# A change to a kernel

A Trainium2 kernel in raw Bass. Each change is traced through the code before it is run; then its result is given, and at the end why.

## The inputs

From the reference program:

~~~python
kernel_name = 'mk_recurrent_d2_jaxref_r8_1f1211'
~~~

The reference program's inputs, by name, type and shape:

~~~text
L0_attn_x: float32 [16, 256, 128]
L0_attn_Wq: float32 [128, 1024]
L0_attn_Wk: float32 [128, 1024]
L0_attn_Wv: float32 [128, 1024]
L0_attn_Wo: float32 [1024, 128]
L0_attn_bo: float32 [128]
L0_ffn_router_DE: float32 [128, 8]
L0_ffn_w1_eDF: float32 [8, 128, 352]
L0_ffn_w3_eDF: float32 [8, 128, 352]
L0_ffn_w2_eFD: float32 [8, 352, 128]
L0_ffn_ws1_DF: float32 [128, 352]
L0_ffn_ws3_DF: float32 [128, 352]
L0_ffn_ws2_FD: float32 [352, 128]
L1_attn_Wq: float32 [128, 128]
L1_attn_bq: float32 [128]
L1_attn_Wk: float32 [128, 128]
L1_attn_bk: float32 [128]
L1_attn_Wv: float32 [128, 128]
L1_attn_bv: float32 [128]
L1_attn_Wo: float32 [128, 128]
L1_attn_bo: float32 [128]
L1_ffn_wqkv: float32 [2, 128, 1536]
L1_ffn_q_scale: float32 [2, 64]
L1_ffn_k_scale: float32 [2, 64]
L1_ffn_wo: float32 [2, 512, 128]
L1_ffn_ln_g: float32 [2, 128]
L1_ffn_ln_b: float32 [2, 128]
L1_ffn_w1: float32 [2, 128, 682]
L1_ffn_b1: float32 [2, 682]
L1_ffn_w2: float32 [2, 341, 128]
L1_ffn_b2: float32 [2, 128]
~~~

## The kernel

This version passes the check below. Parts that the changes do not touch are left out, as marked.

~~~python
import concourse.bass as bass
from concourse import mybir
from contextlib import ExitStack
FP32 = mybir.dt.float32
INT32 = mybir.dt.int32
UINT32 = mybir.dt.uint32
ALU = mybir.AluOpType
ACT = mybir.ActivationFunctionType
AX = mybir.AxisListType
P = 128
TILES = 4
SEQ = 256
NSEQ = 16
BLOCKS = NSEQ * SEQ // (TILES * P)
ALL = BLOCKS * TILES
TOK = TILES * P
HD = 64
H2 = HD // 2
INNER0 = 1024
HEADS1 = 8
INNER1 = HEADS1 * HD
QKV1 = 3 * INNER1
EXPERTS, FF = 8, 352
FCHUNKS = [(0, 128), (128, 128), (256, 96)]
SLOTS = ALL + EXPERTS
SLOT_PAIRS = SLOTS // 2
WROW = 9 * P
WRING = 6
GLU = 341
GCHUNKS = [(0, 114), (114, 114), (228, 113)]
LH, LD = 16, 8
LE = LD + 1
LCHUNKS = [(0, 6), (6, 5), (11, 5)]
# ... lines 34 to 39 stand in the diff
class Common:
    pass
class Ring:
    def __init__(self, full, done, depth):
        self.full_sem, self.done_sem, self.depth, self.at = full, done, depth, {}
        self.order, self.lane, self.count = [], {}, {}
    def add(self, name, lane=0):
        self.at[name] = len(self.at)
        self.order.append(name)
        before = sum(1 for x in self.count if self.lane[x] == lane)
        self.lane[name], self.count[name] = lane, before + 1
    def full(self, *name):
        return self.at[name] + 1
    def done(self, *name):
        return self.count[name]
    def before(self, *name):
        k = self.at[name] - self.depth
        return (self.lane[self.order[k]], self.count[self.order[k]]) if k >= 0 else (0, 0)
    def free(self, *name):
        return self.before(*name)[1]
    def slot(self, *name):
        return self.at[name] % self.depth
class Chain:
    def __init__(self, eng, sem):
        self.eng, self.sem, self.k = eng, sem, 0
    def __call__(self, ins):
        ins.then_inc(self.sem, 1)
        self.k += 1
        self.eng.wait_ge(self.sem, self.k)
class Step:
    def __init__(self, kind, b, part, i, s, n):
        self.kind, self.b, self.part, self.i, self.s, self.n = kind, b, part, i, s, n
        self.pair = n // 2
USES = {
    "xnT": {"mm": 1}, "v": {"mm": 4}, "wo": {"s": 1}, "ffn": {"s": 1, "pt": 1}, "down0": {"s": 1},
    "xT": {"mm": 1}, "qkv": {"mm": 3}, "lin": {"mm": 1}, "cum": {"mm": 1}, "oT": {"mm": 1}, "s1": {"s": 1},
    "shift": {"mm": 1}, "yT": {"mm": 1}, "glu": {"mm": 3, "s": 3}, "down1": {"s": 1}, "hT": {"mm": 1},
    "eT": {"mm": 1}, "eg": {"s": 2, "pt": 2}, "ed": {"mm": 1},
}
class Plan:
    def __init__(self):
        self.ticks, self.side = [], {}
        self.first, self.end = {}, {}
        self.todo0 = [(0, b, half, i) for b in range(BLOCKS) for half in range(2) for i in range(PAIRS)]
        self.lay_out()
    def steps(self, kind, b, part, i):
        n = sum(1 for x in self.ticks if x)
        self.first[(kind, b, part, i)] = len(self.ticks)
        for s in range(2):
            self.ticks.append(Step(kind, b, part, i, s, n + s))
        self.end[(kind, b, part, i)] = len(self.ticks) - 1
    def fill(self, ticks, pauses):
        start = len(self.ticks)
        while len(self.ticks) - start < ticks:
            at = len(self.ticks) - start
            if at in pauses or at + 1 in pauses or at + 2 > ticks or not self.todo0:
# ... lines 96 to 102 left out
    def qkv_stages(self, at, b, l):
        for t in range(TILES):
            self.put(at + t, "qkv", b, l, t)
        for t in range(TILES):
            self.put(at + t + 1, "mix", b, l, t)
            if t == TILES - 1:
                self.put(at + TILES, "rr", b, l)
            self.put(at + t + 1, "rot", b, l, t)
        self.put(at + TILES + 1, "kn", b, l)
# ... lines 112 to 114 left out
    def lay_out(self):
# ... lines 116 to 131 left out
        self.last = len(self.ticks)
        self.produce = {}
        for key, tick in self.first.items():
            st = self.ticks[tick]
            early = self.first[(*key[:3], 0)] + st.i if st.kind else tick
# ... lines 137 to 150 left out
        for b in range(BLOCKS):
            for l in range(LAYERS):
                w = self.end[(1, b, l, PAIRS - 1)] + 4
# ... lines 154 to 175 left out
            for t, at in enumerate((-1, 0, 6, 7)):
                self.put(l0 + at, "kv", b, t)
# ... lines 178 to 184 left out
        for b in range(BLOCKS):
# ... lines 186 to 194 left out
            for half in range(2):
                self.put(self.end[(0, b, half, PAIRS - 1)] + 4, "wo", 0, b, half)
            c = max(self.end[(0, b, 1, PAIRS - 1)] + 4, e_end + 3)
# ... lines 198 to 202 left out
            if b >= XRING:
                at = max(f1, self.end[(1, b - XRING, 1, PAIRS - 1)] + 12)
                assert at <= c - 2, (b, at, c)
                self.put(at, "xres", b)
# ... lines 207 to 215 left out
        self.before, xn, r = {}, 1, -1
        for tick in sorted(self.side):
            for seg in self.side[tick]:
                if seg[0] == "r":
                    self.before[seg], r = xn, seg[1]
                elif seg[0] == "xload":
                    self.before[seg], xn = r, seg[1]
# ... lines 223 to 231 left out
        last = nc.vector.bn_stats(c.stats[:, t, :], in_of(t))
    link(last)
    for t in range(TILES):
        last = nc.vector.bn_aggr(c.mv[:, t, :], c.stats[:, t, :])
# ... lines 236 to 241 left out
def buffers(nc, ctx, c):
    def sb(name, shape, kind=FP32):
        return ctx.enter_context(nc.sbuf_tensor(name, shape, kind))
    def sem(name):
        return ctx.enter_context(nc.semaphore(name))
    c.x = sb("x", [P, XRING, TILES, P])
    c.ident = sb("ident", [P, P])
    c.mask = [sb("mask0", [P, SEQ]), sb("mask1", [P, SEQ])]
    c.tri = sb("tri", [P, 4, P])
    c.rots = sb("rots", [P, LAYERS, 2, 2, 2, HD])
# ... lines 252 to 284 left out
    c.p = sb("p", [P, 4, SB])
    c.pt = sb("pt", [P, 4, SB])
    c.nmax = sb("nmax", [P, 4, 2])
    c.den = sb("den", [P, 2, 4, 2])
# ... lines 289 to 303 left out
    c.v9 = sb("v9", [P, TILES, LH, LE])
    c.s1 = sb("s1", [P, TILES, P])
    big = sb("big", [P, 8 * 2 * INNER1])
    c.raw = big[:, 0:2048].rearrange("p (t n) -> p t n", t=2)
    c.sq = big[:, 2048:4096].rearrange("p (t n) -> p t n", t=2)
    c.qkr = big[:, 4096:8192].rearrange("p (t n) -> p t n", t=TILES)
    c.kv = big[:, 0:2 * LH * LD * LE].rearrange("p (t n) -> p t n", t=2)
    c.pr = big[:, 2304:3168].rearrange("p (a n) -> p a n", a=2)
    c.nd = big[:, 3168:3744].rearrange("p (t n) -> p t n", t=TILES)
    c.v1 = sb("v1", [P, 2, TILES, INNER1])
    c.xa, c.xb, c.h = (sb(n, [P, TILES, P]) for n in ("xa", "xb", "h"))
    c.s_sb[0] = c.xa
    c.ss = sb("ss", [P, TILES * 2 * HEADS1])
    c.rr = sb("rr", [P, TILES * 2 * HEADS1])
    c.nrq = sb("nrq", [P, LAYERS, TILES, HEADS1])
    c.stats = sb("stats", [P, TILES, 6])
    c.mv = sb("mv", [P, TILES, 2])
    c.rstd = sb("rstd", [P, TILES])
    c.scratch = sb("scratch", [P, 2, 64])
    c.xr = big[:, 4096:8192].rearrange("p (t n) -> p t n", t=ALL)
    c.xrT = [c.xa[:, :, :].rearrange("p t n -> p (t n)"), c.xb[:, :, :].rearrange("p t n -> p (t n)")]
    c.rot = c.h[:, :, :].rearrange("p t n -> p (t n)").rearrange("p (s f a d) -> p s f a d", s=2, f=2, a=2)
    c.qks = c.s1[:, 0:2, :].rearrange("p t n -> p (t n)").rearrange("p (a l d) -> p a l d", a=2, l=LAYERS)
    q4 = c.qkb
    c.scores, c.hot, c.pa, c.pb = (q4[:, i, :].rearrange("p (t e) -> p t e", e=EXPERTS) for i in range(4))
    c.stats_all = c.xn0[:, :, :].rearrange("p t n -> p (t n)")[:, 0:6 * ALL].rearrange("p (t n) -> p t n", t=ALL)
    v9f = c.v9[:, :, :, :].rearrange("p t h e -> p (t h e)")
    c.cmp = v9f[:, 0:SLOTS * EXPERTS].rearrange("p (t e) -> p t e", e=EXPERTS)
    c.cmp8 = v9f[:, 0:ALL * EXPERTS].rearrange("p (e t) -> p e t", e=EXPERTS)
    c.few = c.mn[:, 0, :]
    c.zero = c.xn1
    c.wg = big[:, 0:WRING * WROW].rearrange("p (r n) -> p r n", r=WRING)
    free = c.v1[:, :, :, :].rearrange("p a t n -> p (a t n)")
    c.xs = free[:, 0:512].rearrange("p (a s n) -> p a s n", a=2, s=2)
    c.xgT = free[:, 512:1024].rearrange("p (a n) -> p a n", a=2)
    c.eo = free[:, 1024:1536].rearrange("p (a s n) -> p a s n", a=2, s=2)
    c.eth = ff[:, 0:2 * SB].rearrange("p (a n) -> p a n", a=2)
    c.emid = free[:, 2048:2048 + 4 * SB].rearrange("p (a n) -> p a n", a=4)
    c.ps = [ctx.enter_context(nc.psum_tensor(f"ps{i}", [P, 512], FP32)) for i in range(8)]
    c.mm_ps, c.s_ps, c.pt_ps, c.o_ps = c.ps[0:2], c.ps[2:4], c.ps[4:6], c.ps[6:8]
# ... lines 344 to 349 stand in the diff
    c.stats_ready, c.xr_ready, c.xr_pool_ready, c.hot_ready, c.best_ready, c.best_sig, c.gate_ready, c.pos_ready = (
        sem(n) for n in ("stats_ready", "xr_ready", "xr_pool_ready", "hot_ready", "best_ready", "best_sig", "gate_ready", "pos_ready"))
    c.scores_full, c.cum_full, c.zero_ready, c.zero_filled, c.scattered = (
        sem(n) for n in ("scores_full", "cum_full", "zero_ready", "zero_filled", "scattered"))
    c.tables_ready, c.hT_zero, c.eth_ready, c.r_loaded = (sem(n) for n in ("tables_ready", "hT_zero", "eth_ready", "r_loaded"))
    c.xn0_ready, c.th_ready, c.fth_ready, c.comb_done = (sem(n) for n in ("xn0_ready", "th_ready", "fth_ready", "comb_done"))
    c.xn1_ready, c.mn_ready, c.ex_ready, c.phi_ready, c.kv_ready, c.o1_ready = (
        sem(n + "_ready") for n in ("xn1", "mn", "ex", "phi", "kv", "o1"))
    c.ss_ready, c.t2_ready, c.rot_ready, c.r_ready, c.kn_ready = (sem(n + "_ready") for n in ("ss", "t2", "rot", "r", "kn"))
    c.xag_ready, c.hn_ready, c.fin_th, c.out_ready = (sem(n) for n in ("xag_ready", "hn_ready", "fin_th", "out_ready"))
    c.rstd_ready, c.prod_ready, c.sum_ready = (sem(n + "_ready") for n in ("rstd", "prod", "sum"))
    c.x0_loaded = sem("x0_loaded")
    c.xr_loaded = [sem(f"xr_loaded{i}") for i in range(4)]
    c.x_loaded = [sem(f"x_loaded{i}") for i in range(XRING)]
    c.stored = [sem(f"stored{i}") for i in range(XRING)]
    c.xs_loaded = [sem(f"xs_loaded{i}") for i in range(2)]
    c.wg_loaded = [sem(f"wg_loaded{i}") for i in range(WRING)]
    c.eo_stored = [sem(f"eo_stored{i}") for i in range(2)]
def count_units(c, plan):
    mm, s, pt, o = (Ring(f, d, 2) for f, d in ((c.mm_full, c.mm_done), (c.s_full, c.s_done),
                                                (c.pt_full, c.pt_done), (c.pv_done, c.o_done)))
    rings = {"mm": mm, "s": s, "pt": pt}
    for i in range(BLOCKS):
        mm.add(("rT", i))
    for t in range(TILES):
        mm.add(("v", 0, 0, t))
    mm.add(("q", 0))
    mm.add(("k", 0))
    o.add(("scores",))
    o.add(("cum",))
    plan.combs, combs = {}, 0
    plan.whitened, whitened = {}, [0, 0]
    for tick in range(plan.length):
        for which, st in plan.produce.get(tick, ()):
            mm.add(("qk"[which], st.pair))
        if st := plan.step(tick):
            for h in range(2):
                s.add(("s", st.n, h))
        if st := plan.step(tick - 1):
            for h in range(2):
                pt.add(("t", st.n, h), lane=h)
# ... lines 391 to 405 left out
    return mm, s, pt, o
def last_pair(plan, kind, b, part):
    return plan.ticks[plan.end[(kind, b, part, PAIRS - 1)]].pair
# ... lines 409 to 412 left out
def tensor(nc, pe, c, plan, mm, s, pt, o):
    MM, LAST = nc.tensor.matmul, PAIRS - 1
    def mm_bank(*name):
        if mm.free(*name):
            pe.wait_ge(c.mm_done, mm.free(*name))
        return c.mm_ps[mm.slot(*name)]
    def s_bank(*name):
        if s.free(*name):
            pe.wait_ge(c.s_done, s.free(*name))
        return c.s_ps[s.slot(*name)]
    def pt_bank(*name):
        lane, n = pt.before(*name)
        if n:
            pe.wait_ge((c.pt_done, c.pt_done_act)[lane], n)
        return c.pt_ps[pt.slot(*name)]
    def to_features(bank, src):
        for t in range(TILES):
            last = nc.tensor.transpose(bank[:, t * P:(t + 1) * P], src[:, t, :], c.ident[:, :])
        last.then_inc(c.mm_full, 1)
    def values_of_tokens(b, half):
        for t in range(TILES):
            bank = mm_bank("v", b, half, t)
            MM(bank[:, :], c.xnT[:, b % 2, t * P:(t + 1) * P], c.wv[:, half * 512:(half + 1) * 512],
               start=True, stop=True).then_inc(c.mm_full, 1)
    def produce(which, st):
        bank = mm_bank("qk"[which], st.pair)
        if st.kind == 0:
            a = (st.part * PAIRS + st.i) * P
            if st.part == 0 and st.i == 0 and which == 0:
                pe.wait_ge(c.mm_done, mm.done("rT", st.b) if st.b < 2 else mm.done("xnT", st.b, 0))
            MM(bank[:, :], c.wqk[which][:, a:a + P], c.xnT[:, st.b % 2, :], start=True, stop=True).then_inc(c.mm_full, 1)
        else:
            if st.i == 0:
                g = LAYERS * st.b + st.part
                if which == 0:
                    pe.wait_ge(c.rot_ready, TILES * (g + 1))
                else:
                    pe.wait_ge(c.kn_ready, TILES * (g + 1))
            a = which * INNER1 + st.i * P
            for t in range(TILES):
                last = nc.tensor.transpose(bank[:, t * P:(t + 1) * P], c.qkr[:, t, a:a + P], c.ident[:, :])
            last.then_inc(c.mm_full, 1)
    def logits(st):
        if st.s == 0:
            pe.wait_ge(c.mm_done, mm.done("k", st.pair))
        banks = [s_bank("s", st.n, h) for h in range(2)]
        q, k = (c.qk[a][:, st.pair % 4, st.s * SEQ:(st.s + 1) * SEQ] for a in range(2))
# ... lines 460 to 465 stand in the diff
    def transposes(st):
        for h in range(2):
# ... lines 468 to 474 stand in the diff
        bank = c.o_ps[o.slot("o", st.pair)]
        if st.s == 0:
            pe.wait_ge(c.o_done, o.free("o", st.pair))
            if st.i == 0:
                pe.wait_ge(c.mm_done, mm.done("qkv", st.b, st.part, LAST, 2) if st.kind else mm.done("v", st.b, st.part, LAST))
        v = (c.v0, c.v1)[st.kind][:, st.part, :, :]
        pe.wait_ge(c.pt_done, pt.done("t", st.n, 0))
# ... lines 482 to 487 stand in the diff
        for h in range(2):
            f, a = HD * h, st.i * P + HD * h
            last = MM(bank[f:f + HD, q + P:q + SEQ], v[:, 2 * st.s + 1, a:a + HD], pts[h][:, SEQ:SB], start=False, stop=True)
        last.then_inc(c.pv_done, 1)
    def merge(pair):
        bank = mm_bank("m", pair)
        pe.wait_ge(c.rdx_ready, pair + 1)
        for t in range(TILES):
            last = nc.tensor.transpose(bank[:, t * P:(t + 1) * P], c.rdx[:, t * P:(t + 1) * P], c.ident[:, :])
        last.then_inc(c.mm_full, 1)
    def xnT(b):
        bank = mm_bank("xnT", b, 0)
        pe.wait_ge(c.xn0_ready, b - 1)
        to_features(bank, c.xn0)
    def v(b, half):
        pe.wait_ge(c.mm_done, mm.done("rT", b) if b < 2 else mm.done("xnT", b, 0))
        values_of_tokens(b, half)
    def wo(kind, b, part):
        bank = s_bank("wo", kind, b, part, 0)
        pe.wait_ge(c.o_done, o.done("o", last_pair(plan, kind, b, part)))
        for t in range(TILES):
            for i in range(PAIRS):
                w = c.wo1[:, part, i, :] if kind else c.wo0[:, part * PAIRS + i, :]
                last = MM(bank[:, t * P:(t + 1) * P], c.attT[kind][:, i, t * P:(t + 1) * P], w, start=i == 0, stop=i == LAST)
        last.then_inc(c.s_full, 1)
    def ffn(b, ch):
        f0, rows = FCHUNKS[ch]
        bank = s_bank("ffn", b, ch, 0)
        MM(bank[0:rows, :], c.sh1[:, f0:f0 + rows], c.xnT[:, b % 2, :], start=True, stop=True).then_inc(c.s_full, 1)
        bank = pt_bank("ffn", b, ch, 0)
        MM(bank[0:rows, :], c.sh3[:, f0:f0 + rows], c.xnT[:, b % 2, :], start=True, stop=True).then_inc(c.pt_full, 1)
    def down0(b):
        bank = s_bank("down0", b, 0)
        pe.wait_ge(c.pt_done, pt.done("ffn", b, 2, 0))
        for t in range(TILES):
            for i, (f0, rows) in enumerate(FCHUNKS):
                last = MM(bank[:, t * P:(t + 1) * P], c.th[0:rows, i, t * P:(t + 1) * P], c.sh2[0:rows, i, :],
                          start=i == 0, stop=i == 2)
        last.then_inc(c.s_full, 1)
    def route():
        pe.wait_ge(c.hot_ready, 1)
        bank = c.o_ps[o.slot("cum")]
        hot = flat(c.hot)
        MM(bank[:, 0:256], c.tri[:, 0, :], hot, start=True, stop=True)
        MM(bank[:, 256:512], c.tri[:, 1, :], hot, start=True, stop=True).then_inc(c.cum_full, 1)
    def eT(i):
        bank = mm_bank("eT", i, 0)
# ... lines 535 to 538 left out
    def eg(i):
        pe.wait_ge(c.mm_done, mm.done("eT", i, 0))
        for a in range(2):
            slot = 2 * i + a
            pe.wait_ge(c.wg_loaded[slot % WRING], 16 * (slot // WRING + 1))
            w = c.wg[:, slot % WRING, :]
            bank = s_bank("eg", i, a)
            for ch in range(3):
                last = MM(bank[:, ch * P:(ch + 1) * P], w[:, ch * P:(ch + 1) * P], c.xgT[:, i % 2, a * P:(a + 1) * P],
                          start=True, stop=True)
            last.then_inc(c.s_full, 1)
            bank = pt_bank("eg", i, a)
            for ch in range(3):
                last = MM(bank[:, ch * P:(ch + 1) * P], w[:, SB + ch * P:SB + (ch + 1) * P],
                          c.xgT[:, i % 2, a * P:(a + 1) * P], start=True, stop=True)
            last.then_inc(c.pt_full, 1)
    def ed(i):
        bank = mm_bank("ed", i, 0)
        pe.wait_ge(c.pt_done, pt.done("eg", i, 1))
        for a in range(2):
            w = c.wg[:, (2 * i + a) % WRING, :]
            for ch in range(3):
                last = MM(bank[:, a * P:(a + 1) * P], c.emid[:, (2 * i + a) % 4, ch * P:(ch + 1) * P],
                          w[:, 2 * SB + ch * P:2 * SB + (ch + 1) * P], start=ch == 0, stop=ch == 2)
        last.then_inc(c.mm_full, 1)
    def xT(b):
        bank = mm_bank("xT", b, 0)
        pe.wait_ge(c.xn1_ready, b + 1)
        to_features(bank, c.xn1)
    def lin(b, t):
        bank = mm_bank("lin", b, t, 0)
        pe.wait_ge(c.mm_done, mm.done("xT", b, 0))
        MM(bank[:, 0:3 * P], c.xT[:, t * P:(t + 1) * P], flat(c.lw), start=True, stop=True).then_inc(c.mm_full, 1)
    def qkv(b, l, t):
        pe.wait_ge(c.mm_done, mm.done("hT", b, 0) if l else mm.done("xT", b, 0))
        for i in range(3):
            bank = mm_bank("qkv", b, l, t, i)
            MM(bank[:, :], c.hT[:, t * P:(t + 1) * P], c.wqkv[:, l, i * INNER1:(i + 1) * INNER1],
               start=True, stop=True).then_inc(c.mm_full, 1)
    def cum(b, t, part):
        h0, nh = LCHUNKS[part]
        bank = mm_bank("cum", b, t, part, 0)
# ... lines 581 to 583 left out
        last = MM(bank[:, 0:n], c.tri[:, 0, :], c.kv[:, t % 2, a:a + n], start=True, stop=t % 2 == 0)
        if t % 2:
            last = MM(bank[:, 0:n], c.tri[:, 1, :], c.kv[:, 0, a:a + n], start=False, stop=True)
        last.then_inc(c.mm_full, 1)
    def oT(b):
        bank = mm_bank("oT", b, 0)
        pe.wait_ge(c.o1_ready, b + 1)
        to_features(bank, c.o1)
    def s1(b):
        bank = s_bank("s1", b, 0)
        pe.wait_ge(c.mm_done, mm.done("oT", b, 0))
        for t in range(TILES):
            last = MM(bank[:, t * P:(t + 1) * P], c.oT[:, t * P:(t + 1) * P], c.lwo[:, :], start=True, stop=True)
        last.then_inc(c.s_full, 1)
    def shift(b, l):
        bank = mm_bank("shift", b, l, 0)
        pe.wait_ge(c.s_done, s.done("wo", 1, b, l, 0))
        halves = lambda a, f: a.rearrange("p (s o) n -> p o s n", o=2)[:, :, :, f * HD:(f + 1) * HD]
        out, xa = bank[:, :].rearrange("p (t n) -> p t n", t=TILES), c.xa[:, :, :]
        MM(out[:, :, 0:HD], c.ident[:, :], xa[:, :, 0:HD], start=True, stop=True)
        out, xa = halves(out, 1), halves(xa, 1)
        MM(out[:, 0, :, :], c.tri[:, 2, :], xa[:, 0, :, :], start=True, stop=True)
        MM(out[:, 1, :, :], c.tri[:, 2, :], xa[:, 1, :, :], start=True, stop=False)
        MM(out[:, 1, :, :], c.tri[:, 3, :], xa[:, 0, :, :], start=False, stop=True).then_inc(c.mm_full, 1)
    def yT(b, l):
        bank = mm_bank("yT", b, l, 0)
        pe.wait_ge(c.hn_ready, LAYERS * b + l + 1)
        to_features(bank, c.h)
    def glu(b, l):
        pe.wait_ge(c.mm_done, mm.done("yT", b, l, 0))
        for i, (f0, rows) in enumerate(GCHUNKS):
            bank = mm_bank("glu", b, l, i)
            MM(bank[0:rows, :], c.g1[:, l, GLU + f0:GLU + f0 + rows], c.yT[:, :], start=True, stop=True).then_inc(c.mm_full, 1)
            bank = s_bank("glu", b, l, i)
            MM(bank[0:rows, :], c.g1[:, l, f0:f0 + rows], c.yT[:, :], start=True, stop=True).then_inc(c.s_full, 1)
    def down1(b, l):
        bank = s_bank("down1", b, l, 0)
        pe.wait_ge(c.s_done, s.done("glu", b, l, 2))
        for t in range(TILES):
            for i, (f0, rows) in enumerate(GCHUNKS):
                last = MM(bank[:, t * P:(t + 1) * P], c.gl[0:rows, i, t * P:(t + 1) * P], c.g2[0:rows, l, i, :],
                          start=i == 0, stop=i == 2)
        last.then_inc(c.s_full, 1)
    def hT(b):
        bank = mm_bank("hT", b, 0)
# ... lines 629 to 634 left out
    def scores(i):
        pe.wait_ge(c.mm_done, mm.done("rT", i))
        bank = c.o_ps[o.slot("scores")]
        src = c.xnT[:, i, :] if i < 2 else c.xrT[i % 2]
        for t in range(TILES):
            a = (TILES * i + t) * EXPERTS
            last = MM(bank[:, a:a + EXPERTS], src[:, t * P:(t + 1) * P], c.router[:, :], start=True, stop=True)
# ... lines 642 to 644 left out
        bank = mm_bank("rT", i)
# ... lines 646 to 653 left out
    produce(0, plan.step(0))
    produce(1, plan.step(0))
    for tick in range(plan.length):
        for which, st in plan.produce.get(tick, ()):
            produce(which, st)
        if plan.step(tick):
            logits(plan.step(tick))
        if plan.step(tick - 1):
            transposes(plan.step(tick - 1))
        if tick == 4:
            pe.wait_ge(c.wo_loaded, 16 * 2)
            pe.wait_ge(c.sh_loaded, 16 * 4)
            pe.wait_ge(c.p1_loaded, c.P1_LOADS)
        for seg in plan.side.get(tick, ()):
            if seg[0] in stage:
                stage[seg[0]](*seg[1:])
        if st := plan.step(tick - 2):
            values(st)
            if st.s == 1:
                merge(st.pair)
def scalar(nc, act, c, plan, mm, s, pt, o):
    A = nc.scalar.activation
    def mm_bank(*name):
        act.wait_ge(c.mm_full, mm.full(*name))
        return c.mm_ps[mm.slot(*name)]
    def evacuate(dst, *name):
        A(dst, mm_bank(*name)[:, :], ACT.Copy).then_inc(c.mm_done, 1)
    def shifted(bank):
        two = lambda a: a.rearrange("p (s t) -> p s t", s=2)
        A(c.hT[0:HD, :], bank[0:HD, :], ACT.Copy)
        A(two(c.hT[HD:P, :])[:, :, 1:SEQ], two(bank[HD:P, :])[:, :, 0:SEQ - 1], ACT.Copy).then_inc(c.mm_done, 1)
    def values_of_tokens(b, half):
        for t in range(TILES):
            evacuate(c.v0[:, half, t, :], "v", b, half, t)
    def produce(which, st):
        evacuate(c.qk[which][:, st.pair % 4, :], "qk"[which], st.pair)
    def exps(st):
        if st.s == 0 and st.pair >= 2:
            act.wait_ge(c.rden_ready, st.pair - 1)
        for h in range(2):
# ... lines 694 to 701 stand in the diff
            act.wait_ge(c.o_done, o.done("o", pair - 1))
        evacuate(c.rT[:, :], "m", pair)
    def copies(st):
        u = 2 * st.n + 1
# ... lines 706 to 712 stand in the diff
            act.wait_ge(c.o1_ready, b)
        A(c.qkb[:, t, :], bank[:, 0:2 * P], ACT.Copy)
        A(c.v9[:, t, :, 0:LD], bank[:, 2 * P:3 * P].rearrange("p (h d) -> p h d", h=LH), ACT.Copy).then_inc(c.mm_done, 1)
    def cum(b, t, part):
        n, u = LCHUNKS[part][1] * LD * LE, (TILES * b + t) * 3 + part
        bank = mm_bank("cum", b, t, part, 0)
        if u >= 2:
            act.wait_ge(c.sum_ready, u - 1)
        A(c.pr[:, u % 2, 0:n], bank[:, 0:n], ACT.Copy).then_inc(c.mm_done, 1)
    def xnT(b):
        evacuate(c.xnT[:, b % 2, :], "xnT", b, 0)
    def ffn(b, ch):
        rows = FCHUNKS[ch][1]
        if ch == 0 and b:
            act.wait_ge(c.comb_done, b)
        act.wait_ge(c.s_full, s.full("ffn", b, ch, 0))
        bank = c.s_ps[s.slot("ffn", b, ch, 0)]
        A(c.th[0:rows, ch, :], bank[0:rows, :], ACT.Tanh, scale=0.5).then_inc(c.th_ready, 1)
    def comb(b):
        act.wait_ge(c.s_done, s.done("down0", b, 0))
        A(c.f_th[:, :], c.f_sb[:, :], ACT.Tanh, scale=0.25).then_inc(c.fth_ready, 1)
    def eT(i):
        bank = mm_bank("eT", i, 0)
        A(c.xgT[:, i % 2, :], bank[:, 0:2 * P], ACT.Copy).then_inc(c.mm_done, 1)
    def eg(i):
        for a in range(2):
            slot = 2 * i + a
            act.wait_ge(c.s_full, s.full("eg", i, a))
            if i:
                act.wait_ge(c.pt_done, pt.done("eg", i - 1, a))
            A(c.eth[:, a, :], c.s_ps[s.slot("eg", i, a)][:, 0:SB], ACT.Tanh, scale=0.5).then_inc(c.eth_ready, 1)
    def ed(i):
        bank = mm_bank("ed", i, 0)
        if i >= 2:
            act.wait_ge(c.eo_stored[i % 2], 16 * (i // 2))
        A(flat(c.eo[:, i % 2, :, :]), bank[:, 0:2 * P], ACT.Copy).then_inc(c.mm_done, 1)
    def xT(b):
        bank = mm_bank("xT", b, 0)
        A(c.xT[:, :], bank[:, :], ACT.Copy)
        shifted(bank)
    def qkv(b, l, t):
# ... lines 754 to 758 left out
        for i in range(2):
            bank = mm_bank("qkv", b, l, t, i)
            a = i * INNER1
            A(c.sq[:, t % 2, a:a + INNER1], bank[:, :], ACT.Square)
            A(c.raw[:, t % 2, a:a + INNER1], bank[:, :], ACT.Copy).then_inc(c.mm_done, 1)
        evacuate(c.v1[:, l, t, :], "qkv", b, l, t, 2)
    def phi(b, t):
        act.wait_ge(c.mn_ready, TILES * b + t + 1)
        A(c.mn[:, t % 2, :], c.mn[:, t % 2, :], ACT.Exp).then_inc(c.ex_ready, 1)
# ... lines 768 to 771 left out
    def yT(b, l):
        bank = mm_bank("yT", b, l, 0)
        A(c.yT[:, :], bank[:, :], ACT.Identity, scale=c.ln[:, 0, l:l + 1], bias=c.ln[:, 1, l:l + 1]).then_inc(c.mm_done, 1)
    def glu(b, l):
        act.wait_ge(c.comb_done, plan.combs[("glu", b, l)])
        for i, (f0, rows) in enumerate(GCHUNKS):
            bank = mm_bank("glu", b, l, i)
            A(c.gl[0:rows, i, :], bank[0:rows, :], ACT.Gelu, bias=c.gb1[0:rows, l, 1, i:i + 1]).then_inc(c.mm_done, 1)
    def hT(b):
        shifted(mm_bank("hT", b, 0))
    def fin(b):
        act.wait_ge(c.s_done, s.done("down1", b, 1, 0))
        A(flat(c.h), flat(c.xb), ACT.Tanh, scale=0.5).then_inc(c.fin_th, 1)
    stage = {"xnT": xnT, "v": values_of_tokens, "ffn": ffn, "comb": comb, "eT": eT, "eg": eg, "ed": ed, "xT": xT,
             "qkv": qkv, "phi": phi, "oT": oT, "shift": shift, "yT": yT, "glu": glu, "hT": hT, "fin": fin, "lin": lin,
             "cum": cum}
    for i in range(BLOCKS):
        evacuate(c.xnT[:, i, :] if i < 2 else c.xrT[i % 2], "rT", i)
    values_of_tokens(0, 0)
    produce(0, plan.step(0))
    produce(1, plan.step(0))
    act.wait_ge(c.best_ready, 1)
    A(c.best[:, :], c.best[:, :], ACT.Tanh, scale=0.5).then_inc(c.best_sig, 1)
    for tick in range(plan.length):
        for which, st in plan.produce.get(tick, ()):
            produce(which, st)
        if plan.step(tick):
            exps(plan.step(tick))
        if plan.step(tick - 1):
            copies(plan.step(tick - 1))
        if tick == 4:
            act.wait_ge(c.p1_loaded, c.P1_LOADS)
            act.wait_ge(c.hT_zero, 1)
        for seg in plan.side.get(tick, ()):
            if seg[0] in stage:
                stage[seg[0]](*seg[1:])
        if (st := plan.step(tick - 2)) and st.s == 1:
            merge(st.pair)
def vector(nc, dve, c, plan, mm, s, pt, o):
    V = nc.vector
    TT, STT, TS, TR = V.tensor_tensor, V.scalar_tensor_tensor, V.tensor_scalar, V.tensor_reduce
    link = Chain(dve, c.chain)
    def s_bank(*name):
        dve.wait_ge(c.s_full, s.full(*name))
        return c.s_ps[s.slot(*name)]
    def pt_bank(*name):
        dve.wait_ge(c.pt_full, pt.full(*name))
        return c.pt_ps[pt.slot(*name)]
    def own(*name):
        dve.wait_ge(c.s_done, s.done(*name))
    four = lambda a: a.rearrange("p (t n) -> p t n", t=TILES)
    def masked(st):
        for h in range(2):
            u = 2 * st.n + h
# ... lines 826 to 835 stand in the diff
    def copies(st):
        u = 2 * st.n
# ... lines 838 to 844 stand in the diff
            dve.wait_ge(c.rdx_ready, st.pair)
        V.reciprocal(c.rden[:, :], c.den[:, st.pair % 2, :, :].rearrange("p u i -> p (u i)")).then_inc(c.rden_ready, 1)
    def scaled(st):
        dve.wait_ge(c.pv_done, st.n + 1)
        dve.wait_ge(c.mm_done, mm.done("m", st.pair))
        TT(c.attT[st.kind][:, st.i, :], c.o_ps[o.slot("o", st.pair)][:, :], c.rT[:, :], ALU.mult)\
            .then_inc(c.o_done, 1)
    def wo(kind, b, part):
        bank = four(s_bank("wo", kind, b, part, 0)[:, :])
        if kind == 0 and part == 0:
            TT(c.s_sb[b][:, :, :], bank, wide(c.bo[:, :], TILES), ALU.add).then_inc(c.s_done, 1)
        elif kind == 0:
            own("wo", 0, b, 0, 0)
            TT(c.s_sb[b][:, :, :], bank, c.s_sb[b][:, :, :], ALU.add).then_inc(c.s_done, 1)
        else:
            if part == 0:
                dve.wait_ge(c.xn1_ready, b + 1)
            else:
                own("down1", b, 0, 0)
            x = (c.xn1, c.xb)[part]
            TT(c.xa[:, :, :], bank, x[:, :, :], ALU.add).then_inc(c.s_done, 1)
    def ffn(b, ch):
        rows = FCHUNKS[ch][1]
        bank = s_bank("ffn", b, ch, 0)
        dve.wait_ge(c.th_ready, 3 * b + ch + 1)
        th = c.th[0:rows, ch, :]
        STT(out=th, in0=th, scalar=1.0, in1=bank[0:rows, :], op0=ALU.add, op1=ALU.mult).then_inc(c.s_done, 1)
        own("ffn", b, ch, 0)
        bank = pt_bank("ffn", b, ch, 0)
        TT(c.th[0:rows, ch, :], th, bank[0:rows, :], ALU.mult).then_inc(c.pt_done, 1)
    def down0(b):
        bank = s_bank("down0", b, 0)
        dve.wait_ge(c.r_loaded, 64 * (b + 1))
        TT(c.f_sb[:, :], bank[:, :], flat(c.r), ALU.add).then_inc(c.s_done, 1)
    def comb(b):
        dve.wait_ge(c.fth_ready, b + 1)
        dve.wait_ge(c.x_loaded[b % XRING], 16 * (b // XRING + 1))
        own("down0", b, 0)
        link(STT(out=c.f_sb[:, :], in0=c.f_th[:, :], scalar=1.0, in1=c.f_sb[:, :], op0=ALU.add, op1=ALU.mult))
        own("wo", 0, b, 1, 0)
# ... lines 885 to 887 left out
    def route():
# ... lines 889 to 891 left out
        bank = c.o_ps[o.slot("cum")]
        of_tiles = lambda a: a.rearrange("p (t e) -> p t e", e=EXPERTS)
        link(V.tensor_copy(c.pa[:, :, :], of_tiles(bank[:, 256:512])))
        link(V.tensor_copy(c.scores[:, :, :], of_tiles(bank[:, 256:512])))
        a, b = c.pa, c.pb
        for d in (1, 2, 4, 8, 16):
            link(V.tensor_copy(b[:, 0:d, :], a[:, 0:d, :]))
# ... lines 899 to 906 left out
        link(V.tensor_copy(few(1), few(0)))
        at, to = 1, 2
        for d in (1, 2, 4):
            link(V.tensor_copy(few(to)[:, 0:d], few(at)[:, 0:d]))
            link(TT(few(to)[:, d:EXPERTS], few(at)[:, d:EXPERTS], few(at)[:, 0:EXPERTS - d], ALU.add))
            at, to = to, at
        link(TT(c.cmp[:, :, :], few(at).unsqueeze(1).to_broadcast([P, SLOTS, EXPERTS]),
# ... lines 914 to 918 left out
        link(V.tensor_copy(c.wix[:, :], eid))
        link(TT(few(0), few(at), few(0), ALU.subtract))
# ... lines 921 to 929 left out
        V.tensor_copy(c.pos_i[:, :], pos).then_inc(c.pos_ready, 1)
    def tables():
        dve.wait_ge(c.p1_loaded, c.P1_LOADS)
        for l in range(LAYERS):
            for a in range(2):
                sc = lambda lo, hi: c.qks[:, a, l, lo:hi].unsqueeze(1).to_broadcast([P, 2, hi - lo])
                TT(c.rots[:, l, :, 0, a, :], c.rot[:, :, 0, a, :], sc(0, HD), ALU.mult)
                TT(c.rots[:, l, :, 1, a, 0:H2], c.rot[:, :, 1, a, 0:H2], sc(H2, HD), ALU.mult)
                last = TT(c.rots[:, l, :, 1, a, H2:HD], c.rot[:, :, 1, a, H2:HD], sc(0, H2), ALU.mult)
        last.then_inc(c.tables_ready, 1)
        dve.wait_ge(c.tables_ready, 1)
    def eg(i):
        for a in range(2):
# ... lines 943 to 945 left out
            STT(out=th, in0=th, scalar=1.0, in1=bank[:, 0:SB], op0=ALU.add, op1=ALU.mult).then_inc(c.s_done, 1)
# ... lines 947 to 950 left out
            TT(c.emid[:, (2 * i + a) % 4, :], th, bank[:, 0:SB], ALU.mult).then_inc(c.pt_done, 1)
# ... lines 952 to 980 left out
    def o1(b):
# ... lines 982 to 984 left out
        link(V.reciprocal(c.scratch[:, 1, :], c.scratch[:, 0, :]))
# ... lines 986 to 990 left out
        bank = four(s_bank("s1", b, 0)[:, :])
        TT(c.s1[:, :, :], bank, wide(c.lbo[:, :], TILES), ALU.add).then_inc(c.s_done, 1)
    def mix(b, l, t):
        dve.wait_ge(c.mm_done, mm.done("qkv", b, l, t, 1))
        at = t * 2 * HEADS1
        TR(c.ss[:, at:at + 2 * HEADS1], c.sq[:, t % 2, :].rearrange("p (g d) -> p g d", d=HD), axis=AX.X, op=ALU.add)\
# ... lines 997 to 999 left out
        link(TT(four_(c.sq[:, t % 2, :]), four_(c.raw[:, t % 2, :]),
                c.rots[:, l, t % 2, 0, :, :].unsqueeze(2).to_broadcast([P, 2, HEADS1, HD]), ALU.mult))
# ... lines 1002 to 1011 left out
    def kn(b, l):
# ... lines 1013 to 1015 left out
        for t in range(KN_VECTOR):
            k_over_norm(V, c, t).then_inc(c.kn_ready, 1)
    def glu(b, l):
        for i, (f0, rows) in enumerate(GCHUNKS):
# ... lines 1020 to 1024 left out
        bank = s_bank("down1", b, l, 0)
# ... lines 1026 to 1039 left out
    for i in range(4):
        dve.wait_ge(c.xr_loaded[i], 16)
        for t in range(8 * i, 8 * i + 8):
            last = V.bn_stats(c.stats_all[:, t, :], c.xr[:, t, :])
    link(last)
    for t in range(ALL):
        last = V.bn_aggr(c.mv_all[:, t, :], c.stats_all[:, t, :])
# ... lines 1047 to 1051 left out
    for i in range(BLOCKS):
        for t in (4 * i, 4 * i + 1):
            last = whiten(V, c.xr[:, t, :], c.xr[:, t, :], c.mv_all, c.rstd_all, t)
# ... lines 1055 to 1058 left out
    V.tensor_copy(flat(c.scores), c.o_ps[o.slot("scores")][:, 0:256]).then_inc(c.o_done, 1)
    dve.wait_ge(c.o_done, o.done("scores"))
    V.tensor_reduce(c.best[:, :], c.scores[:, :, :], axis=AX.X, op=ALU.max).then_inc(c.best_ready, 1)
# ... lines 1062 to 1082 left out
def k_over_norm(eng, c, t):
    kk = c.qkr[:, t, INNER1:2 * INNER1].rearrange("p (h d) -> p h d", h=HEADS1)
    at = (t * 2 + 1) * HEADS1
    return eng.tensor_tensor(kk, kk, c.rr[:, at:at + HEADS1].unsqueeze(2).to_broadcast([P, HEADS1, HD]), ALU.mult)
def gpsimd(nc, pool, c, plan, mm, s, pt, o, dram):
    G = nc.gpsimd
    link = Chain(pool, c.pool_chain)
    def expand(pair):
# ... lines 1091 to 1094 left out
        for sq in range(2):
            out = c.rdx[:, sq * SEQ:(sq + 1) * SEQ].rearrange("p (i h d) -> p i h d", i=2, h=2)
            last = G.tensor_copy(out, rd[:, sq, :, :].unsqueeze(3).to_broadcast([P, 2, 2, HD]))
# ... lines 1098 to 1111 left out
    def wg(i):
# ... lines 1113 to 1117 left out
        for slot in (2 * i, 2 * i + 1):
            G.indirect_dma_start(c.wg[:, slot % WRING, :], None, dram.wexp[:, :],
                                 bass.IndirectOffsetOnAxis(ap=c.wix[:, slot:slot + 1], axis=0))\
                .then_inc(c.wg_loaded[slot % WRING], 16)
    def r(b):
# ... lines 1123 to 1126 left out
        if plan.before[("r", b)] >= 2:
            pool.wait_ge(c.mm_full, mm.full("xnT", plan.before[("r", b)], 0))
# ... lines 1129 to 1182 left out
    def qkv(b, l, t):
# ... lines 1184 to 1189 left out
        tab = c.rots[:, l, t % 2, 1, :, :].unsqueeze(2).to_broadcast([P, 2, HEADS1, HD])
        G.tensor_tensor(dst[:, :, :, 0:H2], src[:, :, :, H2:HD], tab[:, :, :, 0:H2], ALU.mult)
        G.tensor_tensor(dst[:, :, :, H2:HD], src[:, :, :, 0:H2], tab[:, :, :, H2:HD], ALU.mult).then_inc(c.t2_ready, 1)
# ... lines 1193 to 1206 left out
    pool.memset(c.hT[:, SEQ:SEQ + 1], 0.0).then_inc(c.hT_zero, 1)
# ... lines 1208 to 1218 left out
def sync(nc, sp, c, plan, mm, s, pt, o, dram, w):
# ... lines 1220 to 1222 left out
    for dst, src in ((c.ident[:, :], w["c_ident"]), (c.router[:, :], w["router"]), (c.tri[:, :, :], w["c_tri"]),
                     (c.iota[:, :], w["c_iota"]), (c.col[:, :], w["c_col"]), (c.rank[:, :], w["c_rank"]),
                     (c.mask[0][:, :], w["c_mask0"]), (c.mask[1][:, :], w["c_mask1"])):
# ... lines 1226 to 1240 left out
    for i, n in enumerate("qkv"):
        loads += [(c.lw[:, i, :], w["lW" + n]), (c.lb[:, i, :], w["lb" + n].partition_broadcast(P))]
    loads += [(c.lwo[:, :], w["lWo"]), (c.lbo[:, :], w["lbo"].partition_broadcast(P))]
    for l in range(LAYERS):
        loads += [(c.qks[:, 0, l, :], w["qs"][l].partition_broadcast(P)), (c.qks[:, 1, l, :], w["ks"][l].partition_broadcast(P)),
# ... lines 1246 to 1248 left out
        for i, (f0, rows) in enumerate(GCHUNKS):
# ... lines 1250 to 1265 left out
    def xload(b):
        if b > 2:
            sp.wait_ge(c.mm_full, mm.full("xnT", b - 1, 0))
        if plan.before[("xload", b)] >= 0:
            sp.wait_ge(c.s_done, s.done("down0", plan.before[("xload", b)], 0))
# ... lines 1271 to 1290 left out
        rings = count_units(c, plan)
        c.CONST_LOADS = 16 * 8
        with nc.Block() as block:
            @block.sync
            def _(sp):
                sync(nc, sp, c, plan, *rings, dram, w)
            @block.tensor
            def _(pe):
                tensor(nc, pe, c, plan, *rings)
            @block.scalar
            def _(act):
                scalar(nc, act, c, plan, *rings)
            @block.vector
            def _(dve):
                vector(nc, dve, c, plan, *rings)
            @block.gpsimd
            def _(pool):
                gpsimd(nc, pool, c, plan, *rings, dram)
_INS = {
    "L0_attn_x": "x", "L0_attn_Wq": "Wq", "L0_attn_Wk": "Wk", "L0_attn_Wv": "Wv", "L0_attn_Wo": "Wo",
    "L0_attn_bo": "bo0", "L0_ffn_router_DE": "router", "L0_ffn_ws1_DF": "ws1", "L0_ffn_ws3_DF": "ws3", "L0_ffn_ws2_FD": "ws2",
    "L1_attn_Wq": "lWq", "L1_attn_bq": "lbq", "L1_attn_Wk": "lWk", "L1_attn_bk": "lbk", "L1_attn_Wv": "lWv",
    "L1_attn_bv": "lbv", "L1_attn_Wo": "lWo", "L1_attn_bo": "lbo", "L1_ffn_wqkv": "wqkv",
    "L1_ffn_q_scale": "qs", "L1_ffn_k_scale": "ks", "L1_ffn_wo": "fwo", "L1_ffn_ln_g": "lng",
    "L1_ffn_ln_b": "lnb", "L1_ffn_w1": "g1", "L1_ffn_b1": "gb1", "L1_ffn_w2": "g2", "L1_ffn_b2": "gb2",
}
_TRANSPOSED = ("lWq", "lWk", "lWv", "lWo")
def expert_rows(w1, w3, w2):
    import numpy as np
    rows = np.zeros((EXPERTS, P, WROW), np.float32)
    rows[:, :, 0:FF] = w1
    rows[:, :, SB:SB + FF] = w3
    for i, (f0, n) in enumerate(FCHUNKS):
        rows[:, 0:n, 2 * SB + i * P:2 * SB + (i + 1) * P] = w2[:, f0:f0 + n, :]
    return rows.reshape(EXPERTS * P, WROW)
def constants():
    import numpy as np
    out = {"c_ident": np.eye(P, dtype=np.float32)}
    i, j = np.arange(P)[:, None], np.arange(P)[None, :]
    far = np.float32(-1e25)
# ... lines 1331 to 1338 stand in the diff
    out["c_tri"] = np.stack([(i <= j), np.ones((P, P)), (i + 1 == j), (i == P - 1) & (j == 0)], 1).astype(np.float32)
    half = np.arange(0, HD, 2, dtype=np.float32)
    inv = (1.0 / np.float32(10000.0) ** (half / np.float32(HD))).astype(np.float32)
    t = np.arange(SEQ, dtype=np.float32)
    fr = t[:, None] * inv[None, :]
    fr = np.concatenate([fr, fr], 1)
    base = ((half + np.float32(0.4 * HD)) / np.float32(1.4 * HD)).astype(np.float32)
    sc = base[None, :] ** ((t - SEQ // 2) / np.float32(HD // 2))[:, None]
    sc = np.concatenate([sc, sc], 1)
    sign = np.concatenate([-np.ones(HD // 2), np.ones(HD // 2)]).astype(np.float32)
    rot = np.stack([np.stack([np.cos(fr) * sc, np.cos(fr) / sc], 1),
                    np.stack([np.sin(fr) * sc * sign, np.sin(fr) / sc * sign], 1)], 1).astype(np.float32)
    out["c_rot"] = np.ascontiguousarray(rot.reshape(2, P, 2, 2, HD).transpose(1, 0, 2, 3, 4))
    return out
def kernel(**inputs):
    import numpy as np
    import concourse.bacc as bacc
    from concourse.bass_utils import run_bass_kernel_spmd
    nc = bacc.Bacc("TRN2", target_bir_lowering=False, num_devices=1, dynamic_dma_scratch_size=8192)
    arrays, w = {}, {}
    for name, short in _INS.items():
        a = np.asarray(inputs[name])
        a = np.ascontiguousarray(a.T if short in _TRANSPOSED else a)
        arrays[f"in_{short}"] = a
    arrays["in_wexp"] = expert_rows(*(np.asarray(inputs["L0_ffn_" + n]) for n in ("w1_eDF", "w3_eDF", "w2_eFD")))
    for name, a in constants().items():
        arrays[f"in_{name}"] = a
    for name, a in arrays.items():
        w[name[3:]] = nc.dram_tensor(name, a.shape, mybir.dt.from_np(a.dtype), kind="ExternalInput").ap()
    dram = Common()
    dram.x_in = w.pop("x")
    dram.wexp = w.pop("wexp")
    dram.x_out = nc.dram_tensor("out_x", (NSEQ, SEQ, P), FP32, kind="ExternalOutput").ap()
    dram.xs = nc.dram_tensor("slots_in", (SLOTS * P, P), FP32).ap()
    dram.eo = nc.dram_tensor("slots_out", (SLOTS * P, P), FP32).ap()
    program(nc, Common(), w, dram)
    r = run_bass_kernel_spmd(nc, [arrays], core_ids=[0])
    return r.results[0]["out_x"]
~~~

## The check

Each version is built for the chip and then run in the instruction-level simulator with its race detector on. The run must end, and the outputs must be finite and agree with the reference within bounds. A version can fail by a data race, a semaphore race, a deadlock, NaN or inf, wrong values, a read of memory that it has not written, or a refusal by the build. The simulator fills memory that was never written with NaN and refuses most reads of bytes that still belong to an earlier tile.

## Change 1, to the kernel above

~~~diff
--- before.py
+++ after.py
@@ -34,6 +34,7 @@
 LAYERS = 2
 PAIRS = 4
 SB = 384
+SPANS = [[(0, P), (P, SB)], [(0, P), (P, SEQ)]]
 XRING = 3
 RSQRT_MAGIC = 1597463007.0
 KN_VECTOR = 2
@@ -344,6 +345,7 @@
     c.mm_full, c.mm_done, c.s_full, c.s_done = (sem(n) for n in ("mm_full", "mm_done", "s_full", "s_done"))
     c.pt_full, c.pt_done, c.pt_done_act, c.o_done = (sem(n) for n in ("pt_full", "pt_done", "pt_done_act", "o_done"))
     c.exp_done, c.pv_done, c.rden_ready, c.rdx_ready = (sem(n) for n in ("exp_done", "pv_done", "rden_ready", "rdx_ready"))
+    c.high_done, c.highs = sem("high_done"), 0
     c.chain, c.pool_chain = sem("chain"), sem("pool_chain")
     c.const_loaded, c.wqk_loaded, c.wo_loaded, c.sh_loaded, c.p1_loaded = (
         sem(n + "_loaded") for n in ("const", "wqk", "wo", "sh", "p1"))
@@ -460,6 +462,16 @@
         for h in range(2):
             f = HD * h
             MM(banks[h][:, 0:P], q[f:f + HD, 0:P], k[f:f + HD, 0:P], start=True, stop=True)
+        if st.kind:
+            m = P + HD
+            for qs, out, ks in ((P, P, P), (P, m, HD)):
+                for h in range(2):
+                    f = HD * h
+                    MM(banks[h][0:HD, out:out + HD], q[f:f + HD, qs:qs + HD], k[f:f + HD, ks:ks + HD], start=True, stop=True)
+            for h in range(2):
+                f = HD * h
+                MM(banks[h][HD:P, P:SEQ], q[f:f + HD, m:SEQ], k[f:f + HD, P:SEQ], start=True, stop=True).then_inc(c.s_full, 1)
+            return
         for h in range(2):
             f = HD * h
             MM(banks[h][:, P:SB], q[f:f + HD, P:SEQ], k[f:f + HD, :], start=True, stop=True).then_inc(c.s_full, 1)
@@ -468,7 +480,7 @@
             u = 2 * st.n + h
             bank = pt_bank("t", st.n, h)
             pe.wait_ge(c.exp_done, u + 1)
-            for j in range(3):
+            for j in range(3 - st.kind):
                 last = nc.tensor.transpose(bank[:, j * P:(j + 1) * P], c.p[:, u % 4, j * P:(j + 1) * P], c.ident[:, :])
             last.then_inc(c.pt_full, 1)
     def values(st):
@@ -482,6 +494,22 @@
         pe.wait_ge(c.pt_done_act, pt.done("t", st.n, 1))
         pts = [c.pt[:, (2 * st.n + h) % 4, :] for h in range(2)]
         q = st.s * SEQ
+        if st.kind:
+            m, lo, hi = P + HD, slice(0, HD), slice(HD, P)
+            def product(keys, t, at, end, **flags):
+                for h in range(2):
+                    f, a = HD * h, st.i * P + HD * h
+                    last = MM(bank[f:f + HD, q + at:q + end], v[keys, 2 * st.s + t, a:a + HD], pts[h][keys, at:end], **flags)
+                return last
+            pe.wait_ge(c.pv_done, st.n)
+            product(hi, 0, P, m, start=True, stop=False).then_inc(c.high_done, 1)
+            product(slice(0, P), 0, 0, P, start=False, stop=False)
+            product(slice(0, P), 1, m, SEQ, start=False, stop=False)
+            c.highs += 1
+            pe.wait_ge(c.high_done, c.highs)
+            last = product(lo, 1, P, m, start=False, stop=True)
+            last.then_inc(c.pv_done, 1)
+            return
         for h in range(2):
             f, a = HD * h, st.i * P + HD * h
             MM(bank[f:f + HD, q:q + SEQ], v[:, 2 * st.s, a:a + HD], pts[h][:, 0:SEQ], start=True, stop=False)
@@ -694,8 +722,9 @@
             u = 2 * st.n + h
             act.wait_ge(c.s_done, s.done("s", st.n, h))
             den, p = c.den[:, st.pair % 2, 2 * st.s + h, :], c.p[:, u % 4, :]
+            end = SPANS[st.kind][1][1]
             A(p[:, 0:P], p[:, 0:P], ACT.Exp, bias=c.nmax[:, u % 4, 0:1], scale=-1.0, accum_out=den[:, 0:1])
-            A(p[:, P:SB], p[:, P:SB], ACT.Exp, bias=c.nmax[:, u % 4, 1:2], scale=-1.0, accum_out=den[:, 1:2])\
+            A(p[:, P:end], p[:, P:end], ACT.Exp, bias=c.nmax[:, u % 4, 1:2], scale=-1.0, accum_out=den[:, 1:2])\
                 .then_inc(c.exp_done, 1)
     def merge(pair):
         if pair:
@@ -706,7 +735,8 @@
         act.wait_ge(c.pt_full, pt.full("t", st.n, 1))
         if st.n >= 2:
             act.wait_ge(c.pv_done, st.n - 1)
-        A(c.pt[:, u % 4, :], c.pt_ps[pt.slot("t", st.n, 1)][:, 0:SB], ACT.Copy).then_inc(c.pt_done_act, 1)
+        end = SPANS[st.kind][1][1]
+        A(c.pt[:, u % 4, 0:end], c.pt_ps[pt.slot("t", st.n, 1)][:, 0:end], ACT.Copy).then_inc(c.pt_done_act, 1)
     def lin(b, t):
         bank = mm_bank("lin", b, t, 0)
         if b and t == 0:
@@ -826,10 +856,11 @@
             bank = s_bank("s", st.n, h)
             if st.n >= 2:
                 dve.wait_ge(c.pt_full, pt.full("t", st.n - 2, h))
-            for i, (a, b) in enumerate(((0, P), (P, SB))):
+            for i, (a, b) in enumerate(SPANS[st.kind]):
+                mask = c.mask[1][:, a:b] if st.kind else c.mask[0][:, P * (1 - i):SEQ]
                 g = 2 * st.s + i
                 scale = c.nrq[:, st.part, g, 2 * st.i + h:2 * st.i + h + 1] if st.kind else -0.125
-                last = V.tensor_tensor_reduce(out=c.p[:, u % 4, a:b], in0=bank[:, a:b], in1=c.mask[st.kind][:, P * (1 - i):SEQ],
+                last = V.tensor_tensor_reduce(out=c.p[:, u % 4, a:b], in0=bank[:, a:b], in1=mask,
                                               scale=scale, scalar=3e38, op0=ALU.add, op1=ALU.min,
                                               accum_out=c.nmax[:, u % 4, i:i + 1])
             last.then_inc(c.s_done, 1)
@@ -838,7 +869,8 @@
         bank = pt_bank("t", st.n, 0)
         if st.n >= 2:
             dve.wait_ge(c.pv_done, st.n - 1)
-        V.tensor_copy(c.pt[:, u % 4, :], bank[:, 0:SB]).then_inc(c.pt_done, 1)
+        end = SPANS[st.kind][1][1]
+        V.tensor_copy(c.pt[:, u % 4, 0:end], bank[:, 0:end]).then_inc(c.pt_done, 1)
     def inverse(st):
         dve.wait_ge(c.exp_done, 2 * st.n + 2)
         if st.pair:
@@ -1331,8 +1363,8 @@
     causal = np.where(j <= i, 0, far).astype(np.float32)
     out["c_mask0"] = np.concatenate([np.zeros((P, P), np.float32), causal], 1)
     near = np.where((j <= i) & (i <= j + HD), 0, far).astype(np.float32)
-    before = np.where(i + P <= j + HD, 0, far).astype(np.float32)
-    out["c_mask1"] = np.concatenate([before, near], 1)
+    turned = np.where(np.where(j < HD, j <= i, i <= j - HD), 0, far).astype(np.float32)
+    out["c_mask1"] = np.concatenate([near, np.where(i < HD, turned, near)], 1)
     out["c_rank"] = np.tile(np.arange(EXPERTS, 0, -1, dtype=np.float32), (P, 1))
     out["c_iota"] = np.tile(np.arange(SLOTS, dtype=np.float32), (P, 1))
     out["c_col"] = np.arange(P, dtype=np.float32)[:, None].copy()
~~~

### Trace

1. Inventory of the hunks.
- `SPANS` adds the column spans (0,128),(128,384) for kind 0 and (0,128),(128,256) for kind 1.
- A semaphore `high_done` and a Python counter `c.highs` are added.
- `logits`, kind 1: one wide product per head becomes three smaller ones in the `s_ps` banks, at output partitions 0:64 and 64:128.
- `transposes`: two blocks instead of three for kind 1.
- `values`, kind 1: four products per head in an `o_ps` bank, with waits on `pv_done` and `high_done`.
- `exps`, both `copies` and `masked`: the width comes from `SPANS`, and the mask slice changes.
- `constants`: `c_mask1` gets new contents in the same [128,256] shape.

2. Names and ranges. `SPANS` stands after `SB`, and `P` and `SEQ` come earlier. `SPANS[0][1][1]` is 384 and `SPANS[1][1][1]` is 256. In `masked` at kind 0, i=0 reads mask0 columns 128:256 and i=1 reads 0:256, exactly as before. At kind 1 both slices are 128 wide, and `bank[:, a:b]` and `p[:, u % 4, a:b]` match them. The mask tensor is still [P, SEQ], so its load keeps its size.

3. Logits for kind 1, query tile 1, m = 192. Tuple (128,128,128): queries 128..191 against keys 128..191, into partitions 0:64, columns 128:192. Tuple (128,192,64): the same queries against keys 64..127, into columns 192:256. The last product takes queries 192..255 against keys 128..255, into partitions 64:128, columns 128:256. Together they cover 128 partitions by columns 128:256, and the first MM covers 0:128. Every byte that `masked` reads is therefore written. Partition still equals query index within the tile, so the `nrq` column g = 2s+i stays the right per-partition scale.

4. Does a later `start=True` in the same bank damage earlier scores? The Trainium skill's PSUM page says that the flag clears bits over the bank and quadrants, not data. None of these products accumulates, so the cleared bits cost nothing.

5. Row tiles in logits. Head 0 contracts on partitions 0:64 and always writes `banks[0]`; head 1 contracts on 64:128 and writes `banks[1]`. A bank thus sees only one row tile during a step. Reuse goes through `s_bank`, whose wait on `s_done` follows the vector engine's wait on `s_full`. Output partitions 64:128 are a column tile at 64, which is legal. `s_full` rises once per head on the last product, in head order, as the ring counts. Matmuls complete in program order, so the earlier parts have landed.

6. Mask contents. The window is 0 <= query - key <= 64. Tile 0 uses `near`. Queries 128+i with i >= 64 need keys from 64+i to 128+i, all in tile 1: `near` again. For i < 64, slot j < 64 is key 128+j, allowed when j <= i; the lower bound always holds. Slot j >= 64 is key j, and the old rule i+128 <= j+64 gives i <= j-64. `turned` has exactly these. Row i=0 admits slot 0 and slots 64..127, that is keys 128 and 64..127: 65 keys, as wanted. Row i=63 admits slots 0..63 and slot 127: also 65. Each row keeps its diagonal, so no row is fully masked.
The dropped columns were keys 0..63 for i < 64 and keys 0..127 for i >= 64. The old `before` mask gave them i <= j-64, which is false for each, so they contributed zero.

7. Exponentials and transposes. The accumulator sums columns 128:256, all the live terms for tile 1. Transposes j=0,1 read p columns 0:256, just written, and `last` is the j=1 transpose, so `pt_full` still rises once. Both copies take 0:256 of the bank. Columns 256:384 of `p` and `pt` may be stale in kind 1; is anyone reading them? `values` for kind 1 stops at `SEQ`, and a kind 0 step writes its full 384 before its reads.

8. Values operands, step s. `product(hi, 0, 128, 192)`: slots 64..127 of the first 64 tile-1 queries are keys 64..127, matching `v[64:128, 2s]`. `product(0:128, 0, 0, 128)` is tile 0 by tile 0. `product(0:128, 1, 192, 256)`: slots are keys 128+slot, matching tile 2s+1. `product(lo, 1, 128, 192)`: slots 0..63 are keys 128..191, matching `v[0:64, 2s+1]`. Both operands start at the same partition, 64 for hi and 0 for lo. K=64 with M=64 and output at f = 0 or 64 is a valid tile position.

9. Written-bits in the `o_ps` bank. For s=0, hi with `start=True` runs for each head, clearing the full bank over quadrants 0-1 and then 2-3 and setting columns 128:192. The full products have `start=False` on columns 0:128 and 192:256 whose bits are clear, so they overwrite. The lo product meets set bits on 128:192 and adds. For s=1, q=256, hi clears the bank's bits again; columns 0:256 hold finished data from s=0 that nothing adds to afterwards, so they survive. Columns 256:384 and 448:512 are overwritten and 384:448 accumulate. `scaled` reads all 512 columns, all written. The two middle products never carry `stop=True`; the PSUM page says that this flag has no observable effect, and lo ends the sequence with it.

10. Row tile collision. The page warns that different row tiles writing one bank and quadrant at once raise an error. The hi product uses rows 64:128 and lo uses rows 0:64. Between them stands `pe.wait_ge(c.high_done, c.highs)`. The increment sits on head 1's hi product, and head 0's finished earlier by matmul order. The first kind 1 step waits for 1, the next for 2, the last for its own count; only this function increments and all increments are from PE. The full products use rows 0:128 and share rows with both hi and lo, so neither can stream beside them as a disjoint row tile.

11. Across steps: can lo of s=0 overlap hi of s=1 in the same bank and quadrants? `pe.wait_ge(c.pv_done, st.n)` precedes hi. `pv_done` rises once per step of either kind, so after steps 0..n-1 it reads n. In a kind 1 step n it needs n increments from products already issued. The wait is on earlier work of the same queue, so it cannot cycle. Bank reuse by the pair after next stays behind `o_done`.

12. Other waits. `copies` rewrites `pt` only after `pv_done` reaches n-1, which covers lo of step n-2, since `pv_done` is on lo of head 1. `masked` still waits for `pt_full` of n-2. No wait was removed. One semaphore is added, and no SBUF growth occurs.

13. Weighing. No fault emerged. The riskiest new access is the lo product adding into the bank that the hi product opened from another row tile; the line `pe.wait_ge(c.high_done, c.highs)` closes it, with `pe.wait_ge(c.pv_done, st.n)` closing the next step's side. What remains is how the checker treats overlapping row tiles of unequal height and `start=False` on cleared columns; by the stated rules both hold. The forecast is that the version passes.

Verdict before the run: it passes the check (chance of passing: 85 in 100).

### Result

The version passed the check. It also gave the right result on a Trainium2 chip.

## Why change 1 passed

A near version failed with a data race:

~~~text
PsumBankConflict: PSUM bank conflict (core 0): PE WRITE(ps6) and the earlier PE WRITE(ps6) both use PSUM bank 6, partitions 0-31, and nothing orders them: the earlier instruction is PE instruction #1479 and engine PE is only synchronized with PE instructions through #1474. PSUM collision: two Tensor Engine matmuls from different row tiles (stationary operands at SBUF partitions 0 and 64, tiling mode 64x64) write the same PSUM bank quadrant (partitions 0-63 and 0-63) without ordering. The PE array runs different row tiles of one tiling mode concurrently; on trn2 this is NRT error 1004 (PSUM_COLLISION) at 4 or more fp32 columns per matmul and silently wrong sums at 1-2 columns.
[cut]
~~~

From that version to this one:

~~~diff
--- before.py
+++ after.py
@@ -502,4 +502,5 @@
                     last = MM(bank[f:f + HD, q + at:q + end], v[keys, 2 * st.s + t, a:a + HD], pts[h][keys, at:end], **flags)
                 return last
+            pe.wait_ge(c.pv_done, st.n)
             product(hi, 0, P, m, start=True, stop=False).then_inc(c.high_done, 1)
             product(slice(0, P), 0, 0, P, start=False, stop=False)
~~~

The easiest place to break is the hand-over between the two steps of one pair. Both write the same `o_ps` bank. Step s=0 ends with `product(lo, 1, P, m, ...)`, whose stationary operand `v[0:64]` starts at partition 0. Step s=1 opens with `product(hi, 0, P, m, ...)`, whose stationary operand starts at partition 64. For each head both write the same output partitions, at different columns. The `o_done` wait runs only at `st.s == 0`, so it does not separate them.

The line `pe.wait_ge(c.pv_done, st.n)` does. `pv_done` rises once per step, on its last product (the last lo product in a kind 1 step), so the count `st.n` means that the previous step's products have completed.

The near version lacks only that line. Its message reports two PE writes to ps6, stationary operands at partitions 0 and 64, tiling mode 64x64, with nothing ordering them. The likely pair is lo of s=0 and hi of s=1, since hi and lo within a step are separated by `high_done`.

The rule comes from the message and from the Trainium skill's PSUM page: TensorE queue order is not enough between different row tiles of one tiling mode writing one bank and quadrant. The arithmetic also holds: hi starts the sum on its columns, lo adds to it, and the other products find cleared bits and overwrite.

The trace in hindsight. The forecast was right. Step 11 decided it: it asked whether lo of s=0 can overlap hi of s=1 and closed that with the `pv_done` wait, the very line whose absence made the near version fail. Step 10 covered the pair inside a step.

Step 6 is false where it says "The dropped columns were keys 0..63 for i < 64". Keys 192..255 are dropped for those queries too, 128 keys per row in all; they are in the future, and the old `near` half masked them, so the conclusion stands.

The pass, with the right result on the chip, settles step 13's doubt about `start=False` on cleared columns and about the mixed tile heights for this kernel as run. Step 11's remark on bank reuse by the pair after next rests in part on left-out lines: the printed part of `count_units` does not show where the `o` units of the pairs are added.

To carry over. When a matmul is split so that products of one tiling mode contract over different partition halves into one PSUM bank and quadrant, look for a completion wait or an explicit drain between every two such products, also from the last one of a step to the first of the next step that reuses the bank.
